# A change to a kernel

A Trainium2 kernel in raw Bass. Each change is traced through the code before it is run; then its result is given, and at the end why.

## The inputs

The reference program's inputs, by name, type and shape:

~~~text
x: float32 [1, 2048, 256]
ctx_1024: float32 [1, 1601, 256]
g_xattn: float32 [1]
g_ffn: float32 [1]
L0_xattn_Wq: float32 [256, 32]
L0_xattn_bq: float32 [32]
L0_xattn_Wk: float32 [256, 32]
L0_xattn_bk: float32 [32]
L0_xattn_Wv: float32 [256, 32]
L0_xattn_bv: float32 [32]
L0_xattn_Wo: float32 [32, 256]
L0_xattn_bo: float32 [256]
L0_ffn_router_w: float32 [256, 8]
L0_ffn_router_b: float32 [8]
L0_ffn_w1: float32 [8, 256, 1024]
L0_ffn_b1: float32 [8, 1024]
L0_ffn_w2: float32 [8, 1024, 256]
L0_ffn_b2: float32 [8, 256]
~~~

## The kernel

This version passes the check below. Parts that the changes do not touch are left out, as marked.

~~~python
from contextlib import ExitStack
import numpy as np
import concourse.bass as bass
from concourse import mybir
F32 = mybir.dt.float32
F32R = mybir.dt.float32r
BF16 = mybir.dt.bfloat16
F16 = mybir.dt.float16
I32 = mybir.dt.int32
U32 = mybir.dt.uint32
ALU = mybir.AluOpType
ACT = mybir.ActivationFunctionType
AX = mybir.AxisListType
P = 128
S = 2048
D = 256
KEYS = 1601
NH = 8
HD = 4
E = 8
TOPK = 512
FF = 1024
EPS = 1e-5
SCALE = 1.0 / np.sqrt(np.float32(D / NH))
QT = S // P
NC = 4
CT = QT // NC
CW = CT * P
NKT = -(-KEYS // P)
FULLKT = KEYS // P
KREST = KEYS - FULLKT * P
HG = 4
NG = NH // HG
KB = [(0, 512), (512, 512), (1024, 512), (1536, KREST)]
NKB = len(KB) * NG
MAXW = 401
MAXSTEP = 400
HALVES = CT * HG * 2
KROW_M = 24
BITS = 30
BIG = 4096.0
KD = D // P
NF = FF // P
NT = TOPK // P
C_ID, C_SEL, C_LOW, C_GRP = 0, 128, 256, 384
C_MASK = 512
C_HEAD = 517
C_PT = 521
C_ONE = C_PT + 2 * QT
C_ALL = C_ONE + 128
C_IOTA = C_ALL
C_END = C_IOTA + TOPK
def constants():
    c = np.zeros((P, C_END), np.float32)
    r = np.arange(P)
    c[:, C_ID:C_ID + P] = np.eye(P)
    c[:, C_SEL:C_SEL + P] = (r[:, None] == 32 * (r[None, :] // 32) + HD)
    c[:, C_LOW:C_LOW + P] = r[:, None] < r[None, :]
    c[:, C_GRP:C_GRP + P] = (r[:, None] // QT) == (r[None, :] // QT)
    part = (r % 32) // HD
    q_part = np.array([0, 0, 1, 1, 0, 2, 0, 0])[part]
    k_part = np.array([0, 1, 0, 1, 2, 0, 0, 0])[part]
    c[:, C_MASK + 0] = -1.0 * (q_part >= 1)
    c[:, C_MASK + 1] = -1.0 * (q_part >= 2)
    c[:, C_MASK + 2] = -1.0 * (k_part >= 1)
    c[:, C_MASK + 3] = -1.0 * (k_part >= 2)
    c[:, C_MASK + 4] = (r % 32 == KROW_M) | (r % 32 == KROW_M + 1)
    for hh in range(HG):
        c[:, C_HEAD + hh] = r // 32 == hh
    c[:, C_PT:C_PT + 2 * QT:2] = r[:, None]
    c[:, C_PT + 1:C_PT + 2 * QT:2] = np.arange(QT)[None, :]
    c[:, C_ONE:C_ONE + P] = 1.0
    c[:, C_IOTA:] = np.arange(TOPK)[None, :]
    bits = np.broadcast_to((1 << np.arange(BITS - 1, -1, -1)).astype(np.int32), (P, BITS))
    return c, np.ascontiguousarray(bits)
def build(nc, x, ctxt, g_x, g_f, Wq, bq, Wk, bk, Wv, bv, Wo, bo, rw, rb, w1, b1, w2, b2, cf, cbits, out, x2d):
    x_v = x.rearrange("o (p t) d -> (o p) t d", t=QT)
    out_v = out.rearrange("o (p t) d -> (o p) t d", t=QT)
    out_rows = out.rearrange("o s d -> (o s) d")
# ... lines 80 to 84 left out
    with es:
        def sb(name, shape, dt=F32):
            return es.enter_context(nc.sbuf_tensor(name, shape, dt))
        def sem(name):
            return es.enter_context(nc.semaphore(name))
        cst = sb("cst", [P, C_END])
        bits = sb("bits", [P, BITS], I32)
        ident = cst[:, C_ID:C_ID + P]
        ident_bf = sb("ident_bf", [P, P], BF16)
        low_bf = sb("low_bf", [P, P], BF16)
        grp_bf = sb("grp_bf", [P, P], BF16)
# ... lines 96 to 103 left out
        w2raw = sb("w2raw", [P, NF, D])
        w1h = sb("w1h", [P, KD, FF], F32R)
        w1l = sb("w1l", [P, KD, FF], F32R)
        w2h = sb("w2h", [P, NF, D], F32R)
        w2l = sb("w2l", [P, NF, D], F32R)
        arena = ExitStack()
        def ar(name, shape, dt=F32):
            return arena.enter_context(nc.sbuf_tensor(name, shape, dt))
# ... lines 112 to 149 left out
        with nc.sbuf_tensor("ctx_sb", [P, NKT, D], F32) as ctx_sb, nc.sbuf_tensor("ctxT", [P, KD, KEYS], F32) as ctxT:
# ... lines 151 to 156 left out
        toks = sb("toks", [P, NT, D])
# ... lines 158 to 160 left out
        h1h = sb("h1h", [P, NF, TOPK], F32R)
# ... lines 162 to 167 left out
        rsum = sb("rsum", [P, QT])
        score = sb("score", [P, E, QT])
        scoreT = sb("scoreT", [P, P])
        ge = sb("ge", [P, P])
        cand = sb("cand", [P, 1], I32)
        thr = sb("thr", [P, 1], I32)
        met = sb("met", [P, 1])
        cnt = sb("cnt", [P, 1], BF16)
        dthr = sb("dthr", [P, P])
        gteq = sb("gteq", [P, 2, E * QT], BF16)
        onesw = sb("onesw", [P, 2 * E * QT])
# ... lines 179 to 188 left out
        gall = sb("gall", [P, E, NT])
        idx_new = sb("idx_new", [P, NT], U32)
        idx_get = sb("idx_get", [P, NT], U32)
        idx_put = sb("idx_put", [P, NT], U32)
        ps = es.enter_context(nc.psum_tensor("ps", [P, 8, 512], F32))
        PV, JOB = 6, 7
        job = ps[:, JOB, :]
        s_cst, s_wts, s_gate, s_rwts, s_b1, s_b2 = [sem(n) for n in ("consts_in", "weights_in", "gates_in", "router_in", "b1_in", "b2_in")]
# ... lines 197 to 214 left out
        s_dve = sem("vector_chain")
        s_rd, s_re, s_sct, s_cnt, s_tot, s_dthr, s_thrb, s_gteq, s_rank, s_pos = [sem(n) for n in (
            "router_shifted", "router_exp", "score_transposed", "tile_counts", "expert_counts", "threshold_diag",
            "threshold_spread", "above_and_equal", "ranks", "positions")]
        s_score = sem("router_scores")
        s_oh, s_sl, s_slt, s_idx, s_idxt = [sem(n) for n in ("onehots", "slots", "slots_taken", "indices", "indices_taken")]
        s_ip, s_ig = sem("put_indices"), sem("get_indices")
        s_gat, s_tr, s_th, s_tl = sem("rows_gathered"), sem("rows_transposed"), sem("rows_high"), sem("rows_low")
        s_w1in, s_w2in, s_w1h, s_w1l, s_w2h, s_w2l = [sem(n) for n in ("w1_in", "w2_in", "w1_high", "w1_low", "w2_high", "w2_low")]
        s_W1, s_hf, s_hh, s_hl = sem("up_done"), sem("h_ready"), sem("h_high"), sem("h_low")
        s_W2, s_bi, s_eo, s_put = sem("down_done"), sem("b2_added"), sem("expert_out"), sem("rows_added")
        block = es.enter_context(nc.Block())
        def kt_rows(kt):
            return P if kt < FULLKT else KREST
        def at_least(eng, s, n):
            if isinstance(n, int) and n <= 0:
                return
            eng.wait_ge(s, n)
        def apart(eng, s, n):
            at_least(eng, s, n)
            if not isinstance(n, int):
                eng.nop(nofuse=True)
        MS = NKT - 2
        def halves_of(kt):
            return range(HALVES * min(kt, MS) // MS, HALVES * min(kt + 1, MS) // MS)
        @block.sync
        def _(sp):
            sp.sem_inc(s_x2st, 16)
            sp.dma_start(cst[:, :], cf).then_inc(s_cst, 16)
            for j in range(3):
                sp.dma_start(ctx_sb[:, 4 * j:4 * j + 4, :], ctx_v[:, 4 * j:4 * j + 4, :]).then_inc(s_ctx[j], 16)
            sp.dma_start(ctx_sb[0:KREST, FULLKT, :], ctxt[0, FULLKT * P:KEYS, :]).then_inc(s_ctx[3], 16)
            for t, w in ((wk_sb, Wk), (wq_sb, Wq), (wv_sb, Wv)):
                sp.dma_start(t[:, :, :], w.rearrange("(k p) n -> p k n", p=P)).then_inc(s_wts, 16)
            for j, b in enumerate((bq, bk, bv)):
                sp.dma_start(bias_sb[0:1, 32 * j:32 * j + 32], b.rearrange("(o n) -> o n", o=1)).then_inc(s_wts, 16)
            for c in range(NC):
                sp.dma_start(xs[:, CT * c:CT * c + CT, :], x_v[:, CT * c:CT * c + CT, :]).then_inc(s_x[c], 16)
            for j, g in enumerate((g_x, g_f)):
                sp.dma_start(gates[:, j:j + 1], g.partition_broadcast(P)).then_inc(s_gate, 16)
            sp.dma_start(bob[:, :], bo.partition_broadcast(P)).then_inc(s_gate, 16)
            sp.wait_ge(s_zero, 1)
            for h in range(NH):
                hh = h % HG
                sp.dma_start(wo_r[32 * hh:32 * hh + HD, h // HG, :], Wo[HD * h:HD * h + HD, :]).then_inc(s_rwts, 16)
            sp.dma_start(rw_sb[:, :, :], rw.rearrange("(k p) e -> p k e", p=P)).then_inc(s_rwts, 16)
            sp.dma_start(rb_sb[:, :], rb.rearrange("(e o) -> e o", o=1)).then_inc(s_rwts, 16)
            sp.dma_start(bits[:, :], cbits).then_inc(s_rwts, 16)
            sp.dma_start(b1_sb[:, :], b1.rearrange("e (f p) -> (e f) p", p=P)).then_inc(s_b1, 16)
            sp.dma_start(b2b[:, :, :], b2.rearrange("e h -> (e h)").partition_broadcast(P)).then_inc(s_b2, 16)
            sp.dma_start(w1raw[:, :, :], w1_v[:, 0, :, :]).then_inc(s_w1in, 16)
            sp.dma_start(w2raw[:, :, :], w2_v[:, 0, :, :]).then_inc(s_w2in, 16)
            with sp.Fori(0, NC) as c:
                sp.wait_ge(s_x1, 2 * c + 2)
                sp.dma_start(out_v[:, bass.ts(c, CT), :], xs[:, bass.ts(c, CT), :]).then_inc(s_out1, 16)
                sp.wait_ge(s_x2, c + 1)
                sp.dma_start(x2_v[:, bass.ts(c, CT), :], x2[:, :, :]).then_inc(s_x2st, 16)
            with sp.Fori(1, E) as e:
                sp.wait_ge(s_w1h, e)
                sp.wait_ge(s_w1l, e)
                sp.dma_start(w1raw[:, :, :], w1_v[:, bass.ds(e, 1), :, :]).then_inc(s_w1in, 16)
                sp.wait_ge(s_w2h, e)
                sp.wait_ge(s_w2l, e)
                sp.dma_start(w2raw[:, :, :], w2_v[:, bass.ds(e, 1), :, :]).then_inc(s_w2in, 16)
            sp.wait_ge(s_out1, 16 * NC)
            sp.wait_ge(s_x2st, 16 * (NC + 1))
            sp.wait_ge(s_put, 16 * NT * E)
        @block.gpsimd
        def _(pool):
# ... lines 284 to 286 left out
            nc.gpsimd.memset(wkr[:, :, :, :], 0.0)
            nc.gpsimd.memset(bqkr[:, :, :], 0.0).then_inc(s_zero, 1)
            nc.gpsimd.memset(mparts[:, :, :, :], 0.0).then_inc(s_zero, 1)
            nc.gpsimd.memset(vp[:, :, :, :, :], 0.0).then_inc(s_zero, 1)
            def rstd(c, mv, rs, s_mv, s_ve, s_rs):
                apart(pool, s_mv, c + 1)
                nc.gpsimd.tensor_scalar(rs[:, :], mv[:, :, 1], EPS, None, ALU.add).then_inc(s_ve, 1)
                apart(pool, s_ve, c + 1)
                nc.gpsimd.tensor_tensor(rs[:, :], rs[:, :], mhalfp[:, :], ALU.pow).then_inc(s_rs, 1)
            def add_bo(c):
                apart(pool, s_xn, c + 1)
                nc.gpsimd.tensor_tensor(xs[:, bass.ts(c, CT), :], xs[:, bass.ts(c, CT), :],
                                        bob[:, :].unsqueeze(1).to_broadcast([P, CT, D]), ALU.add).then_inc(s_xb, 1)
            rstd(0, mv1, rstd1, s_mv1, s_ve1, s_rs1)
            pool.wait_ge(s_bob, 1)
            add_bo(0)
            def chunk(i, last, first):
                if not last:
                    rstd(i + 1, mv1, rstd1, s_mv1, s_ve1, s_rs1)
                    add_bo(i + 1)
                if not first:
                    rstd(i - 1, mv2, rstd2, s_mv2, s_ve2, s_rs2)
# ... lines 309 to 312 left out
            rstd(NC - 1, mv2, rstd2, s_mv2, s_ve2, s_rs2)
            def w1_low(e):
                pool.wait_ge(s_w1h, e + 1)
                nc.gpsimd.tensor_tensor(w1l[:, :, :], w1raw[:, :, :], w1h[:, :, :].bitcast(F32), ALU.subtract).then_inc(s_w1l, 1)
            def w2_low(e):
                pool.wait_ge(s_w2h, e + 1)
                nc.gpsimd.tensor_tensor(w2l[:, :, :], w2raw[:, :, :], w2h[:, :, :].bitcast(F32), ALU.subtract).then_inc(s_w2l, 1)
            def gather(e):
                pool.wait_ge(s_idx, e + 1)
                nc.gpsimd.tensor_copy(idx_get[:, :], idx_new[:, :]).then_inc(s_ig, 1)
                pool.wait_ge(s_ig, e + 1)
                for t in range(NT):
                    nc.gpsimd.indirect_dma_start(
                        out=toks[:, t, :], out_offset=None, in_=x2d,
                        in_offset=bass.IndirectOffsetOnAxis(ap=idx_get[:, t:t + 1], axis=0)).then_inc(s_gat, 16)
            def scatter(e):
                for t in range(NT):
                    apart(pool, s_eo, NT * e + t + 1)
                    nc.gpsimd.indirect_dma_start(
                        out=out_rows, out_offset=bass.IndirectOffsetOnAxis(ap=idx_put[:, t:t + 1], axis=0),
                        in_=eo[:, t, :], in_offset=None, compute_op=ALU.add).then_inc(s_put, 16)
            w1_low(0)
            pool.wait_ge(s_x2st, 16 * (NC + 1))
            gather(0)
            w2_low(0)
            pool.wait_ge(s_out1, 16 * NC)
            def expert(e):
                pool.wait_ge(s_idx, e + 2)
                at_least(pool, s_put, 16 * NT * e)
                apart(pool, s_gat, 16 * NT * (e + 1))
                nc.gpsimd.tensor_copy(idx_put[:, :], idx_get[:, :]).then_inc(s_ip, 1)
                apart(pool, s_ip, e + 1)
                nc.gpsimd.tensor_copy(idx_get[:, :], idx_new[:, :]).then_inc(s_ig, 1)
                pool.wait_ge(s_ig, e + 2)
                apart(pool, s_tr, KD * (e + 1))
                for t in range(NT):
                    nc.gpsimd.indirect_dma_start(
                        out=toks[:, t, :], out_offset=None, in_=x2d,
                        in_offset=bass.IndirectOffsetOnAxis(ap=idx_get[:, t:t + 1], axis=0)).then_inc(s_gat, 16)
                w1_low(e + 1)
                scatter(e)
                w2_low(e + 1)
            expert(0)
            with pool.Fori(1, E - 1) as e:
                expert(e)
            pool.wait_ge(s_put, 16 * NT * (E - 1))
            nc.gpsimd.tensor_copy(idx_put[:, :], idx_get[:, :]).then_inc(s_ip, 1)
            pool.wait_ge(s_ip, E)
            scatter(E - 1)
        @block.scalar
        def _(act):
            act.wait_ge(s_gate, 48)
            nc.scalar.activation(tg[:, :], gates[:, :], ACT.Tanh).then_inc(s_tg, 1)
            def take(dst, src, s):
                return nc.scalar.activation(dst, src, ACT.Copy).then_inc(s, 1)
            def qk_bias(n, g, w, col, bank, s_ready, cnt_ready):
                act.wait_ge(s_ready, cnt_ready)
                at_least(act, s_rows, n - 1)
                nc.scalar.activation(xf[:, g, 0:w], ps[:, bank, 0:w], ACT.Identity,
                                     bias=biasqk[:, col:col + 1]).then_inc(s_xf, 1)
            for j in range(4):
                for k in range(KD):
# ... lines 375 to 383 left out
            def take_T(c):
                for k in range(KD):
                    act.wait_ge(s_T, KD * c + k + 1)
                    take(xnT[:, k, :], job, s_Tt)
# ... lines 388 to 390 left out
            def exps(c, g, kt, i0):
                w = kt_rows(kt)
                step = NKT * (2 * c + g) + kt
                par = (NKT * g + kt) % 2
                for hh in range(HG):
                    act.wait_ge(s_sc, HG * step + hh + 1)
                    if hh == 0:
                        at_least(act, s_pv, step - 1)
                    nc.scalar.activation(probs[0:w, par, hh, :], ps[0:w, hh % 2, :], ACT.Exp,
                                         scale=float(SCALE)).then_inc(s_ex, 1)
            def take_o(u, g):
                act.wait_ge(s_pv, NKT * (u + 1))
                take(osb[:, g, :], ps[:, PV, :], s_o)
            def take_X(c):
                for k in range(KD):
                    act.wait_ge(s_X, KD * c + k + 1)
                    take(x2T[:, k, :], job, s_Xt)
            def take_R(c):
                act.wait_ge(s_R, c + 1)
                nc.scalar.activation(lgT[:, :], ps[0:E, JOB, :], ACT.Identity, bias=rb_sb[:, :]).then_inc(s_lgT, 1)
# ... lines 411 to 436 left out
            take_o(2 * NC - 1, 1)
            def w1_high(e):
                act.wait_ge(s_w1in, 16 * (e + 1))
                take(w1h[:, :, :], w1raw[:, :, :], s_w1h)
            def w2_high(e):
                act.wait_ge(s_w2in, 16 * (e + 1))
                take(w2h[:, :, :], w2raw[:, :, :], s_w2h)
            take_X(NC - 1)
            take_R(NC - 1)
            act.wait_ge(s_rd, 1)
            nc.scalar.activation(rex[:, :, :], rex[:, :, :], ACT.Exp).then_inc(s_re, 1)
            w1_high(0)
            w2_high(0)
            def rows_high(e):
                for k in range(KD):
                    act.wait_ge(s_tr, KD * e + k + 1)
                    take(tokh[:, k, :], ps[:, 1 + k, :], s_th)
            rows_high(0)
            def expert(e, more):
                for f in range(NF):
                    n = NF * e + f
                    bank = 3 + f % 2
                    act.wait_ge(s_W1, n + 1)
                    at_least(act, s_hl, n - 1)
                    bias = b1T[:, bass.ds(n, 1)]
                    nc.scalar.activation(hf[:, f % 2, :], ps[:, bank, :], ACT.Relu, bias=bias).then_inc(s_hf, 1)
                    nc.scalar.activation(h1h[:, f, :], ps[:, bank, :], ACT.Relu, bias=bias).then_inc(s_hh, 1)
                    if f == 1:
                        if not (isinstance(e, int) and e == 0):
                            w2_high(e)
                if more:
                    rows_high(e + 1)
                    w1_high(e + 1)
                for t in range(NT):
                    n = NT * e + t
                    act.wait_ge(s_bi, n + 1)
                    if t == 0:
                        at_least(act, s_put, 16 * NT * e)
                    nc.scalar.activation(eo[:, t, :], biased[:, t % 2, :], ACT.Copy,
                                         scale=gall[:, bass.ds(e, 1), t]).then_inc(s_eo, 1)
            expert(0, True)
            with act.Fori(1, E - 1) as e:
# ... lines 479 to 481 left out
        def _(dve):
            chain = [0]
            def link(ins):
                chain[0] += 1
                ins.then_inc(s_dve, 1)
                dve.wait_ge(s_dve, chain[0])
            dve.wait_ge(s_cst, 16)
            nc.vector.tensor_copy(ident_bf[:, :], ident)
# ... lines 490 to 511 left out
            def ln_stats(c, src, st, mv, s_st, s_mv):
                for t in range(CT):
                    last = nc.vector.bn_stats(st[:, t, :], src(t))
                last.then_inc(s_st, 1)
                apart(dve, s_st, c + 1)
                for t in range(CT):
                    last = nc.vector.bn_aggr(mv[:, t, :], st[:, t, :])
                last.then_inc(s_mv, 1)
            def ln_apply(c, src, dst, mv, rs, s_rs, s_done):
                dve.wait_ge(s_rs, c + 1)
                for t in range(CT):
                    last = nc.vector.tensor_scalar(dst[:, t, :], src(t), mv[:, t, 0:1], rs[:, t:t + 1], ALU.subtract, ALU.mult)
                last.then_inc(s_done, 1)
            def xs_tile(c):
                return lambda t: xs[:, bass.ds(CT * c + t, 1), :]
            def ln1_stats(c):
                ln_stats(c, xs_tile(c), stats1, mv1, s_st1, s_mv1)
            def ln1_apply(c):
                at_least(dve, s_T, KD * c)
                ln_apply(c, xs_tile(c), xn, mv1, rstd1, s_rs1, s_xn)
            def ln2_stats(c):
                apart(dve, s_x1, 2 * c + 2)
                ln_stats(c, xs_tile(c), stats2, mv2, s_st2, s_mv2)
            def ln2_apply(c):
                dve.wait_ge(s_x2st, 16 * (c + 1))
                ln_apply(c, xs_tile(c), x2, mv2, rstd2, s_rs2, s_x2)
            def split(n, half, w, mask, dst):
                dve.wait_ge(s_xf, n + 1)
                src = xf[:, half, 0:w]
                nc.vector.tensor_copy(c1[:, 0:w], src).then_inc(s_c1, 1)
                dve.wait_ge(s_c1, n + 1)
                nc.vector.scalar_tensor_tensor(t1[:, 0:w], c1[:, 0:w], cst[:, C_MASK + mask:C_MASK + mask + 1], src,
                                               ALU.mult, ALU.add).then_inc(s_t1, 1)
                dve.wait_ge(s_t1, n + 1)
                nc.vector.tensor_copy(c2[:, 0:w], t1[:, 0:w]).then_inc(s_c2, 1)
                dve.wait_ge(s_c2, n + 1)
                nc.vector.scalar_tensor_tensor(dst, c2[:, 0:w], cst[:, C_MASK + mask + 1:C_MASK + mask + 2], t1[:, 0:w],
                                               ALU.mult, ALU.add).then_inc(s_rows, 1)
# ... lines 550 to 566 left out
            def max_half(u, j):
                dve.wait_ge(s_mm, HALVES * u + j + 1)
                b = 2 + 2 * (j % 2)
                nc.vector.tensor_reduce(mhalf[:, j:j + 1], ps[:, b:b + 2, 0:MAXW], AX.XY, ALU.max).then_inc(s_mr, 1)
            def max_parts(u):
                dve.wait_ge(s_mr, HALVES * (u + 1))
                nc.vector.tensor_reduce(nmax[:, :], mhalf[:, :].rearrange("p (n h) -> p n h", h=2), AX.X, ALU.max,
                                        negate=True).then_inc(s_nm, 1)
                dve.wait_ge(s_nm, u + 1)
                at_least(dve, s_mpl, u)
                nm = nmax[:, :].rearrange("p (t h) -> p t h", h=HG)
                nc.vector.tensor_copy(mparts[:, :, :, KROW_M], nm).then_inc(s_mhi, 1)
                dve.wait_ge(s_mhi, u + 1)
                nc.vector.tensor_tensor(mparts[:, :, :, KROW_M + 1], nm, mparts[:, :, :, KROW_M], ALU.subtract).then_inc(s_mp, 1)
            def q_full(u, c, g):
                dve.wait_ge(s_mpl, u + 1)
                at_least(dve, s_sc, HG * NKT * (u - 1))
                nc.vector.tensor_tensor(qfull[:, g, :], job, qrows[:, g, bass.ts(c, CW)], ALU.add).then_inc(s_qf, 1)
            def normalise(u, c, g):
                dve.wait_ge(s_S, u + 1)
                nc.vector.reciprocal(rec[:, :], job).then_inc(s_rec, 1)
                dve.wait_ge(s_rec, u + 1)
                nc.vector.tensor_tensor(onT[:, g, :], osb[:, g, :], rec[:, :], ALU.mult).then_inc(s_on, 1)
            def residual(c, j):
                dve.wait_ge(s_W, 2 * c + j + 1)
                dve.wait_ge(s_xb, c + 1)
                rows = xs[:, bass.ds(CT * c + 2 * j, 2), :]
                nc.vector.scalar_tensor_tensor(rows, job.rearrange("p (t d) -> p t d", t=2), tg[:, 0:1], rows,
                                               ALU.mult, ALU.add).then_inc(s_x1, 1)
            def take_L(c):
                dve.wait_ge(s_L, c + 1)
                nc.vector.tensor_copy(lg[:, bass.ts(c, CT), :], job[:, 0:CT * E].rearrange("p (t e) -> p t e", e=E)).then_inc(s_lg, 1)
# ... lines 599 to 653 left out
            dve.wait_ge(s_b1p, 1)
            nc.vector.tensor_copy(b1T[:, :], ps[:, 2, 0:E * NF]).then_inc(s_b1t, 1)
            take_L(c)
            dve.wait_ge(s_lg, NC)
# ... lines 658 to 660 left out
            nc.vector.tensor_tensor(rex[:, :, :], lg[:, :, :], rmax[:, :].unsqueeze(2).to_broadcast([P, QT, E]),
                                    ALU.subtract).then_inc(s_rd, 1)
            nc.vector.memset(thr[:, :], 0)
            nc.vector.memset(onesw[:, :], 1.0)
            nc.vector.tensor_copy(dat[:, :, :, 0:2], cst[:, C_PT:C_PT + 2 * QT].rearrange("p (t j) -> p t j", j=2)
                                  .unsqueeze(1).to_broadcast([P, E, QT, 2]))
            dve.wait_ge(s_re, 1)
            link(nc.vector.tensor_reduce(rsum[:, :], rex[:, :, :], AX.X, ALU.add))
            link(nc.vector.reciprocal(rsum[:, :], rsum[:, :]))
            nc.vector.tensor_tensor(score[:, :, :], rex[:, :, :].rearrange("p t e -> p e t"),
                                    rsum[:, :].unsqueeze(1).to_broadcast([P, E, QT]), ALU.mult).then_inc(s_score, 1)
            dve.wait_ge(s_sct, 1)
            link(nc.vector.tensor_copy(scoreT[:, :], ps[:, 0, 0:P]))
            base = chain[0]
            with dve.Fori(0, BITS) as b:
                nc.vector.tensor_tensor(cand[:, :], thr[:, :], bits[:, bass.ds(b, 1)], ALU.bitwise_or).then_inc(s_dve, 1)
                dve.wait_ge(s_dve, base + 3 * b + 1)
                nc.vector.tensor_scalar(ge[:, :], scoreT[:, :], cand[:, :].bitcast(F32), None, ALU.is_ge, ALU.add,
                                        accum_out=cnt[:, :]).then_inc(s_cnt, 1)
                dve.wait_ge(s_tot, b + 1)
                nc.vector.scalar_tensor_tensor(met[:, :], ps[:, 1, 0:1], float(TOPK), cand[:, :].bitcast(F32),
                                               ALU.is_ge, ALU.mult).then_inc(s_dve, 1)
                dve.wait_ge(s_dve, base + 3 * b + 2)
                nc.vector.tensor_tensor(thr[:, :].bitcast(F32), thr[:, :].bitcast(F32), met[:, :], ALU.max).then_inc(s_dve, 1)
                dve.wait_ge(s_dve, base + 3 * b + 3)
            chain[0] = base + 3 * BITS
            nc.vector.tensor_scalar(dthr[:, :], ident, thr[:, :].bitcast(F32), None, ALU.mult).then_inc(s_dthr, 1)
            dve.wait_ge(s_thrb, 1)
            sc_flat = score[:, :, :].rearrange("p e t -> p (e t)")
# ... lines 690 to 712 left out
            def onehots(e, ts):
                for t in ts:
                    if t == 0:
                        at_least(dve, s_sl, e)
                    ins = nc.vector.tensor_scalar(onehot[:, t, :], iota_h[:, :], pos[:, bass.ds(QT * e + t, 1)], None, ALU.is_equal)
                    if t == QT - 1:
                        ins.then_inc(s_oh, 1)
            s_slot = s_dve
            ch = chain[0]
            def slots(e):
                dve.wait_ge(s_sl, e + 1)
                nc.vector.tensor_copy(slot[:, :, :], ps[:, 0, 0:5 * NT].rearrange("p (t j) -> p t j", j=5)).then_inc(s_slt, 1)
                dve.wait_ge(s_slt, e + 1)
                at_least(dve, s_ig, e)
                nc.vector.scalar_tensor_tensor(idx_new[:, :], slot[:, :, 0], float(QT), slot[:, :, 1], ALU.mult, ALU.add).then_inc(s_idx, 1)
                nc.vector.tensor_tensor(gsum[:, :], slot[:, :, 2], slot[:, :, 3], ALU.add).then_inc(s_dve, 1)
                dve.wait_ge(s_dve, ch + 2 * e + 1)
                nc.vector.tensor_tensor(gsum[:, :], gsum[:, :], slot[:, :, 4], ALU.add).then_inc(s_dve, 1)
                dve.wait_ge(s_dve, ch + 2 * e + 2)
                nc.vector.tensor_scalar(gall[:, bass.ds(e, 1), :], gsum[:, :].unsqueeze(1), tg[:, 1:2], None, ALU.mult)
            def rows_low(e):
                for k in range(KD):
                    dve.wait_ge(s_th, KD * e + k + 1)
                    nc.vector.tensor_tensor(tokl[:, k, :], ps[:, 1 + k, :], tokh[:, k, :].bitcast(F32), ALU.subtract).then_inc(s_tl, 1)
# ... lines 737 to 742 left out
            def expert(e, more, more2):
                for f in range(NF):
                    n = NF * e + f
                    dve.wait_ge(s_hh, n + 1)
                    nc.vector.tensor_tensor(h1l[:, f, :], hf[:, f % 2, :], h1h[:, f, :].bitcast(F32), ALU.subtract).then_inc(s_hl, 1)
                    if more2:
                        onehots(e + 2, (2 * f, 2 * f + 1))
                if more:
                    rows_low(e + 1)
                if more2:
                    slots(e + 2)
                for t in range(NT):
                    n = NT * e + t
                    dve.wait_ge(s_W2, n + 1)
                    at_least(dve, s_eo, n - 1)
                    nc.vector.tensor_tensor(biased[:, t % 2, :].unsqueeze(1), ps[:, 5 + t % 2, 0:D].unsqueeze(1),
                                            b2b[:, bass.ds(e, 1), :], ALU.add).then_inc(s_bi, 1)
            expert(0, True, True)
            with dve.Fori(1, E - 2) as e:
# ... lines 762 to 765 left out
        def _(pe):
# ... lines 767 to 771 left out
            def k_project(j, g):
                lo, w = KB[j]
                n = NG * j + g
                pe.wait_ge(s_ctt, KD * (j + 1))
                at_least(pe, s_xf, n - 1)
                for k in range(KD):
                    last = mm(ps[:, 4 + g, 0:w], wkr[:, k, g, :], ctxT[:, k, lo:lo + w], start=(k == 0), stop=(k == KD - 1))
                last.then_inc(s_kp, 1)
            def transpose_xn(c, k):
                pe.wait_ge(s_xn, c + 1)
                for t in range(CT):
                    last = nc.tensor.transpose(job[:, P * t:P * t + P], xn[:, t, P * k:P * k + P], ident)
                last.then_inc(s_T, 1)
            def q_project(c, g):
                pe.wait_ge(s_Tt, KD * (c + 1))
                for k in range(KD):
                    last = mm(job, wqr[:, k, g, :], xnT[:, k, :], start=(k == 0), stop=(k == KD - 1))
                last.then_inc(s_Q, 1)
# ... lines 790 to 818 left out
            def max_scores(u, c, g, j):
                t, hh, half = j // (2 * HG), (j // 2) % HG, j % 2
                if j == 0:
                    pe.wait_ge(s_rows, NKB + u + 1)
                at_least(pe, s_mr, HALVES * u + j - 1)
                q = qrows[:, g, bass.ds(CW * c + P * t, P)]
                for b in range(2):
                    lo = MAXSTEP * (2 * half + b)
                    last = mm(ps[:, 2 + 2 * (j % 2) + b, 0:MAXW], q, kpad[:, HG * g + hh, lo:lo + MAXW], start=True, stop=True)
                last.then_inc(s_mm, 1)
            def place_max(u):
                pe.wait_ge(s_mp, u + 1)
                for t in range(CT):
                    last = mm(job[:, P * t:P * t + P], mparts[:, t, :, :].rearrange("p h r -> p (h r)"), ident_bf[:, :], start=True, stop=True)
                last.then_inc(s_mpl, 1)
            def pv(step, c, g, kt):
                w = kt_rows(kt)
                par = (NKT * g + kt) % 2
                pe.wait_ge(s_ex, HG * (step + 1))
                if kt == 0:
                    at_least(pe, s_o, 2 * c + g)
                for hh in range(HG):
                    last = mm(ps[32 * hh:32 * hh + 32, PV, :], vp[0:w, kt, g, hh, :], probs[0:w, par, hh, :],
                              start=(kt == 0), stop=(kt == NKT - 1))
                last.then_inc(s_pv, 1)
            def spread_sums(u, g):
                pe.wait_ge(s_o, u + 1)
                mm(job, cst[:, C_SEL:C_SEL + P], osb[:, g, :], start=True, stop=True).then_inc(s_S, 1)
            def wo(c, j):
                if j == 0:
                    pe.wait_ge(s_on, 2 * c + 2)
                for t in range(2):
                    for g in range(NG):
                        a = P * (2 * j + t)
                        last = mm(job[:, D * t:D * t + D], onT[:, g, a:a + P], wo_r[:, g, :], start=(g == 0), stop=(g == NG - 1))
                last.then_inc(s_W, 1)
            def transpose_x2(c, k):
                pe.wait_ge(s_x2, c + 1)
                for t in range(CT):
                    last = nc.tensor.transpose(job[:, P * t:P * t + P], x2[:, t, P * k:P * k + P], ident)
                last.then_inc(s_X, 1)
            def router(c):
                pe.wait_ge(s_Xt, KD * (c + 1))
                for k in range(KD):
                    last = mm(job[0:E, :], rw_sb[:, k, :], x2T[:, k, :], start=(k == 0), stop=(k == KD - 1))
                last.then_inc(s_R, 1)
            def transpose_logits(c):
                apart(pe, s_lgT, c + 1)
                for t in range(CT):
                    last = nc.tensor.transpose(job[:, E * t:E * t + E], lgT[:, P * t:P * t + P], cst[0:E, C_ID:C_ID + E])
                last.then_inc(s_L, 1)
# ... lines 870 to 879 left out
                def short(fn, reader, *a):
                    at_least(pe, *owner[0])
                    fn(*a)
                    owner[0] = reader
# ... lines 884 to 935 left out
            pe.wait_ge(s_b1, 16)
            nc.tensor.transpose(ps[:, 2, 0:E * NF], b1_sb[:, :], cst[0:E * NF, C_ID:C_ID + E * NF]).then_inc(s_b1p, 1)
            pe.wait_ge(s_x1, 2 * c + 2)
            transpose_x2(c, 0)
# ... lines 940 to 942 left out
            transpose_logits(c)
            pe.wait_ge(s_score, 1)
            nc.tensor.transpose(ps[:, 0, 0:P], score[:, :, :].rearrange("p e t -> p (e t)"), ident).then_inc(s_sct, 1)
            with pe.Fori(0, BITS) as b:
                pe.wait_ge(s_cnt, b + 1)
                mm(ps[:, 1, 0:1], grp_bf[:, :], cnt[:, :], start=True, stop=True).then_inc(s_tot, 1)
            pe.wait_ge(s_dthr, 1)
            mm(ps[:, 2, 0:P], cst[:, C_ONE:C_ONE + P], dthr[:, :], start=True, stop=True).then_inc(s_thrb, 1)
            pe.wait_ge(s_gteq, 1)
            mm(ps[:, 3, 0:256], low_bf[:, :], gteq[:, :, :].rearrange("p j n -> p (j n)"), start=True, stop=True)
            mm(ps[:, 4, 0:P], ones_bf[:, :], gteq[:, 0, :], start=True, stop=True).then_inc(s_rank, 1)
            pe.wait_ge(s_pos, 1)
            def fill_slots(e):
                pe.wait_ge(s_oh, e + 1)
                at_least(pe, s_slt, e)
                for s in range(NT):
                    for t in range(QT):
                        last = mm(ps[:, 0, 5 * s:5 * s + 5], onehot[:, t, P * s:P * s + P],
                                  dat[:, bass.ds(e, 1), t, :], start=(t == 0), stop=(t == QT - 1))
                last.then_inc(s_sl, 1)
            def transpose_rows(e):
                pe.wait_ge(s_gat, 16 * NT * (e + 1))
                at_least(pe, s_tl, KD * e)
                for k in range(KD):
                    for t in range(NT):
                        last = nc.tensor.transpose(ps[:, 1 + k, P * t:P * t + P], toks[:, t, P * k:P * k + P], ident)
                    last.then_inc(s_tr, 1)
            fill_slots(0)
            fill_slots(1)
            transpose_rows(0)
            def expert(e, more, more2):
                pe.wait_ge(s_w1h, e + 1)
                pe.wait_ge(s_w1l, e + 1)
                pe.wait_ge(s_th, KD * (e + 1))
                pe.wait_ge(s_tl, KD * (e + 1))
                for f in range(NF):
                    at_least(pe, s_hh, NF * e + f - 1)
                    terms = [(w, r, k) for k in range(KD) for w, r in ((w1h, tokh), (w1h, tokl), (w1l, tokh))]
                    for n, (w, r, k) in enumerate(terms):
                        last = mm(ps[:, 3 + f % 2, :], w[:, k, P * f:P * f + P], r[:, k, :], start=(n == 0), stop=(n == len(terms) - 1))
                    last.then_inc(s_W1, 1)
                if more:
                    transpose_rows(e + 1)
                if more2:
                    fill_slots(e + 2)
                pe.wait_ge(s_w2h, e + 1)
                pe.wait_ge(s_w2l, e + 1)
                for t in range(NT):
                    at_least(pe, s_bi, NT * e + t - 1)
                    for f in range(NF):
                        if t == 0:
                            pe.wait_ge(s_hl, NF * e + f + 1)
                        for n, (h, w) in enumerate(((h1h, w2h), (h1h, w2l), (h1l, w2h))):
                            last = mm(ps[:, 5 + t % 2, 0:D], h[:, f, P * t:P * t + P], w[:, f, :],
                                      start=(f == 0 and n == 0), stop=(f == NF - 1 and n == 2))
                    last.then_inc(s_W2, 1)
# ... lines 999 to 1003 left out
INS = ["x", "ctx_1024", "g_xattn", "g_ffn", "L0_xattn_Wq", "L0_xattn_bq", "L0_xattn_Wk", "L0_xattn_bk", "L0_xattn_Wv",
       "L0_xattn_bv", "L0_xattn_Wo", "L0_xattn_bo", "L0_ffn_router_w", "L0_ffn_router_b", "L0_ffn_w1", "L0_ffn_b1",
       "L0_ffn_w2", "L0_ffn_b2"]
def kernel(**inputs):
    import concourse.bacc as bacc
    from concourse.bass_utils import run_bass_kernel_spmd
    nc = bacc.Bacc("TRN2", target_bir_lowering=False, num_devices=1)
    arrays = {f"in_{n}": np.ascontiguousarray(inputs[n]) for n in INS}
    arrays["in_consts"], arrays["in_bits"] = constants()
    args = [nc.dram_tensor(n, a.shape, mybir.dt.from_np(a.dtype), kind="ExternalInput").ap() for n, a in arrays.items()]
    out = nc.dram_tensor("out", (1, S, D), F32, kind="ExternalOutput").ap()
    x2d = nc.dram_tensor("x2_rows", (S, D), F32, kind="Internal").ap()
    build(nc, *args, out, x2d)
    r = run_bass_kernel_spmd(nc, [arrays], core_ids=[0])
    return r.results[0]["out"]
~~~

## The check

Each version is built for the chip and then run in the instruction-level simulator with its race detector on. The run must end, and the outputs must be finite and agree with the reference within bounds. A version can fail by a data race, a semaphore race, a deadlock, NaN or inf, wrong values, a read of memory that it has not written, or a refusal by the build. The simulator fills memory that was never written with NaN and refuses most reads of bytes that still belong to an earlier tile.

## Change 1, to the kernel above

~~~diff
--- before.py
+++ after.py
@@ -38,9 +38,14 @@
 HALVES = CT * HG * 2
 KROW_M = 24
 BITS = 30
+DIGIT = 3
+WAYS = 1 << DIGIT
+STEPS = BITS // DIGIT
+TURNS = 2
 BIG = 4096.0
 KD = D // P
 NF = FF // P
+UP_BANKS = (3, 4)
 NT = TOPK // P
 C_ID, C_SEL, C_LOW, C_GRP = 0, 128, 256, 384
 C_MASK = 512
@@ -71,9 +76,9 @@
     c[:, C_PT + 1:C_PT + 2 * QT:2] = np.arange(QT)[None, :]
     c[:, C_ONE:C_ONE + P] = 1.0
     c[:, C_IOTA:] = np.arange(TOPK)[None, :]
-    bits = np.broadcast_to((1 << np.arange(BITS - 1, -1, -1)).astype(np.int32), (P, BITS))
-    return c, np.ascontiguousarray(bits)
-def build(nc, x, ctxt, g_x, g_f, Wq, bq, Wk, bk, Wv, bv, Wo, bo, rw, rb, w1, b1, w2, b2, cf, cbits, out, x2d):
+    digits = np.arange(WAYS)[None, :] << (DIGIT * np.arange(STEPS - 1, -1, -1))[:, None]
+    return c, np.ascontiguousarray(np.broadcast_to(digits.astype(np.int32), (P, STEPS, WAYS)))
+def build(nc, x, ctxt, g_x, g_f, Wq, bq, Wk, bk, Wv, bv, Wo, bo, rw, rb, w1, b1, w2, b2, cf, cdigits, out, x2d):
     x_v = x.rearrange("o (p t) d -> (o p) t d", t=QT)
     out_v = out.rearrange("o (p t) d -> (o p) t d", t=QT)
     out_rows = out.rearrange("o s d -> (o s) d")
@@ -88,7 +93,7 @@
         def sem(name):
             return es.enter_context(nc.semaphore(name))
         cst = sb("cst", [P, C_END])
-        bits = sb("bits", [P, BITS], I32)
+        digits = sb("digits", [P, STEPS, WAYS], I32)
         ident = cst[:, C_ID:C_ID + P]
         ident_bf = sb("ident_bf", [P, P], BF16)
         low_bf = sb("low_bf", [P, P], BF16)
@@ -168,11 +173,11 @@
         rsum = sb("rsum", [P, QT])
         score = sb("score", [P, E, QT])
         scoreT = sb("scoreT", [P, P])
-        ge = sb("ge", [P, P])
-        cand = sb("cand", [P, 1], I32)
+        ge = sb("ge", [P, WAYS, P], BF16)
+        cand = sb("cand", [P, WAYS], I32)
         thr = sb("thr", [P, 1], I32)
-        met = sb("met", [P, 1])
-        cnt = sb("cnt", [P, 1], BF16)
+        met = sb("met", [P, WAYS])
+        cnt = sb("cnt", [P, WAYS], BF16)
         dthr = sb("dthr", [P, P])
         gteq = sb("gteq", [P, 2, E * QT], BF16)
         onesw = sb("onesw", [P, 2 * E * QT])
@@ -189,6 +194,7 @@
         gall = sb("gall", [P, E, NT])
         idx_new = sb("idx_new", [P, NT], U32)
         idx_get = sb("idx_get", [P, NT], U32)
+        idx_mid = sb("idx_mid", [P, NT], U32)
         idx_put = sb("idx_put", [P, NT], U32)
         ps = es.enter_context(nc.psum_tensor("ps", [P, 8, 512], F32))
         PV, JOB = 6, 7
@@ -218,7 +224,7 @@
             "threshold_spread", "above_and_equal", "ranks", "positions")]
         s_score = sem("router_scores")
         s_oh, s_sl, s_slt, s_idx, s_idxt = [sem(n) for n in ("onehots", "slots", "slots_taken", "indices", "indices_taken")]
-        s_ip, s_ig = sem("put_indices"), sem("get_indices")
+        s_ip, s_im, s_ig = sem("put_indices"), sem("middle_indices"), sem("get_indices")
         s_gat, s_tr, s_th, s_tl = sem("rows_gathered"), sem("rows_transposed"), sem("rows_high"), sem("rows_low")
         s_w1in, s_w2in, s_w1h, s_w1l, s_w2h, s_w2l = [sem(n) for n in ("w1_in", "w2_in", "w1_high", "w1_low", "w2_high", "w2_low")]
         s_W1, s_hf, s_hh, s_hl = sem("up_done"), sem("h_ready"), sem("h_high"), sem("h_low")
@@ -259,7 +265,7 @@
                 sp.dma_start(wo_r[32 * hh:32 * hh + HD, h // HG, :], Wo[HD * h:HD * h + HD, :]).then_inc(s_rwts, 16)
             sp.dma_start(rw_sb[:, :, :], rw.rearrange("(k p) e -> p k e", p=P)).then_inc(s_rwts, 16)
             sp.dma_start(rb_sb[:, :], rb.rearrange("(e o) -> e o", o=1)).then_inc(s_rwts, 16)
-            sp.dma_start(bits[:, :], cbits).then_inc(s_rwts, 16)
+            sp.dma_start(digits[:, :, :], cdigits).then_inc(s_rwts, 16)
             sp.dma_start(b1_sb[:, :], b1.rearrange("e (f p) -> (e f) p", p=P)).then_inc(s_b1, 16)
             sp.dma_start(b2b[:, :, :], b2.rearrange("e h -> (e h)").partition_broadcast(P)).then_inc(s_b2, 16)
             sp.dma_start(w1raw[:, :, :], w1_v[:, 0, :, :]).then_inc(s_w1in, 16)
@@ -273,7 +279,7 @@
                 sp.wait_ge(s_w1h, e)
                 sp.wait_ge(s_w1l, e)
                 sp.dma_start(w1raw[:, :, :], w1_v[:, bass.ds(e, 1), :, :]).then_inc(s_w1in, 16)
-                sp.wait_ge(s_w2h, e)
+                sp.wait_ge(s_w2h, 4 * e)
                 sp.wait_ge(s_w2l, e)
                 sp.dma_start(w2raw[:, :, :], w2_v[:, bass.ds(e, 1), :, :]).then_inc(s_w2in, 16)
             sp.wait_ge(s_out1, 16 * NC)
@@ -315,16 +321,26 @@
                 pool.wait_ge(s_w1h, e + 1)
                 nc.gpsimd.tensor_tensor(w1l[:, :, :], w1raw[:, :, :], w1h[:, :, :].bitcast(F32), ALU.subtract).then_inc(s_w1l, 1)
             def w2_low(e):
-                pool.wait_ge(s_w2h, e + 1)
+                apart(pool, s_w2h, 4 * (e + 1))
                 nc.gpsimd.tensor_tensor(w2l[:, :, :], w2raw[:, :, :], w2h[:, :, :].bitcast(F32), ALU.subtract).then_inc(s_w2l, 1)
             def gather(e):
-                pool.wait_ge(s_idx, e + 1)
+                apart(pool, s_idx, e + 1)
                 nc.gpsimd.tensor_copy(idx_get[:, :], idx_new[:, :]).then_inc(s_ig, 1)
-                pool.wait_ge(s_ig, e + 1)
+                apart(pool, s_tr, KD * e)
+                apart(pool, s_ig, e + 1)
                 for t in range(NT):
                     nc.gpsimd.indirect_dma_start(
                         out=toks[:, t, :], out_offset=None, in_=x2d,
                         in_offset=bass.IndirectOffsetOnAxis(ap=idx_get[:, t:t + 1], axis=0)).then_inc(s_gat, 16)
+            def keep_put(e):
+                at_least(pool, s_put, 16 * NT * e)
+                apart(pool, s_im, e + 1)
+                nc.gpsimd.tensor_copy(idx_put[:, :], idx_mid[:, :]).then_inc(s_ip, 1)
+                apart(pool, s_ip, e + 1)
+            def keep_mid(e):
+                apart(pool, s_gat, 16 * NT * (e + 1))
+                nc.gpsimd.tensor_copy(idx_mid[:, :], idx_get[:, :]).then_inc(s_im, 1)
+                apart(pool, s_im, e + 1)
             def scatter(e):
                 for t in range(NT):
                     apart(pool, s_eo, NT * e + t + 1)
@@ -332,33 +348,28 @@
                         out=out_rows, out_offset=bass.IndirectOffsetOnAxis(ap=idx_put[:, t:t + 1], axis=0),
                         in_=eo[:, t, :], in_offset=None, compute_op=ALU.add).then_inc(s_put, 16)
             w1_low(0)
+            w2_low(0)
             pool.wait_ge(s_x2st, 16 * (NC + 1))
             gather(0)
-            w2_low(0)
+            keep_mid(0)
+            gather(1)
             pool.wait_ge(s_out1, 16 * NC)
-            def expert(e):
-                pool.wait_ge(s_idx, e + 2)
-                at_least(pool, s_put, 16 * NT * e)
-                apart(pool, s_gat, 16 * NT * (e + 1))
-                nc.gpsimd.tensor_copy(idx_put[:, :], idx_get[:, :]).then_inc(s_ip, 1)
-                apart(pool, s_ip, e + 1)
-                nc.gpsimd.tensor_copy(idx_get[:, :], idx_new[:, :]).then_inc(s_ig, 1)
-                pool.wait_ge(s_ig, e + 2)
-                apart(pool, s_tr, KD * (e + 1))
-                for t in range(NT):
-                    nc.gpsimd.indirect_dma_start(
-                        out=toks[:, t, :], out_offset=None, in_=x2d,
-                        in_offset=bass.IndirectOffsetOnAxis(ap=idx_get[:, t:t + 1], axis=0)).then_inc(s_gat, 16)
-                w1_low(e + 1)
+            def expert(e, more, more2):
+                if more:
+                    w1_low(e + 1)
+                keep_put(e)
+                if more:
+                    keep_mid(e + 1)
+                if more2:
+                    gather(e + 2)
                 scatter(e)
-                w2_low(e + 1)
-            expert(0)
-            with pool.Fori(1, E - 1) as e:
-                expert(e)
-            pool.wait_ge(s_put, 16 * NT * (E - 1))
-            nc.gpsimd.tensor_copy(idx_put[:, :], idx_get[:, :]).then_inc(s_ip, 1)
-            pool.wait_ge(s_ip, E)
-            scatter(E - 1)
+                if more:
+                    w2_low(e + 1)
+            expert(0, True, True)
+            with pool.Fori(1, E - 2) as e:
+                expert(e, True, True)
+            expert(E - 2, True, False)
+            expert(E - 1, False, False)
         @block.scalar
         def _(act):
             act.wait_ge(s_gate, 48)
@@ -438,15 +449,17 @@
             def w1_high(e):
                 act.wait_ge(s_w1in, 16 * (e + 1))
                 take(w1h[:, :, :], w1raw[:, :, :], s_w1h)
-            def w2_high(e):
+            def w2_high(e, piece):
                 act.wait_ge(s_w2in, 16 * (e + 1))
-                take(w2h[:, :, :], w2raw[:, :, :], s_w2h)
+                a = 2 * piece
+                take(w2h[:, a:a + 2, :], w2raw[:, a:a + 2, :], s_w2h)
             take_X(NC - 1)
             take_R(NC - 1)
             act.wait_ge(s_rd, 1)
             nc.scalar.activation(rex[:, :, :], rex[:, :, :], ACT.Exp).then_inc(s_re, 1)
             w1_high(0)
-            w2_high(0)
+            for piece in range(4):
+                w2_high(0, piece)
             def rows_high(e):
                 for k in range(KD):
                     act.wait_ge(s_tr, KD * e + k + 1)
@@ -455,18 +468,17 @@
             def expert(e, more):
                 for f in range(NF):
                     n = NF * e + f
-                    bank = 3 + f % 2
+                    bank = UP_BANKS[f % 2]
                     act.wait_ge(s_W1, n + 1)
                     at_least(act, s_hl, n - 1)
                     bias = b1T[:, bass.ds(n, 1)]
+                    nc.scalar.activation(h1h[:, f, :], ps[:, bank, :], ACT.Relu, bias=bias).then_inc(s_hh, 1)
                     nc.scalar.activation(hf[:, f % 2, :], ps[:, bank, :], ACT.Relu, bias=bias).then_inc(s_hf, 1)
-                    nc.scalar.activation(h1h[:, f, :], ps[:, bank, :], ACT.Relu, bias=bias).then_inc(s_hh, 1)
-                    if f == 1:
-                        if not (isinstance(e, int) and e == 0):
-                            w2_high(e)
+                    if 1 <= f <= 4 and not (isinstance(e, int) and e == 0):
+                        w2_high(e, f - 1)
                 if more:
+                    w1_high(e + 1)
                     rows_high(e + 1)
-                    w1_high(e + 1)
                 for t in range(NT):
                     n = NT * e + t
                     act.wait_ge(s_bi, n + 1)
@@ -661,6 +673,7 @@
             nc.vector.tensor_tensor(rex[:, :, :], lg[:, :, :], rmax[:, :].unsqueeze(2).to_broadcast([P, QT, E]),
                                     ALU.subtract).then_inc(s_rd, 1)
             nc.vector.memset(thr[:, :], 0)
+            nc.vector.memset(cnt[:, 0:1], float(P))
             nc.vector.memset(onesw[:, :], 1.0)
             nc.vector.tensor_copy(dat[:, :, :, 0:2], cst[:, C_PT:C_PT + 2 * QT].rearrange("p (t j) -> p t j", j=2)
                                   .unsqueeze(1).to_broadcast([P, E, QT, 2]))
@@ -672,18 +685,24 @@
             dve.wait_ge(s_sct, 1)
             link(nc.vector.tensor_copy(scoreT[:, :], ps[:, 0, 0:P]))
             base = chain[0]
-            with dve.Fori(0, BITS) as b:
-                nc.vector.tensor_tensor(cand[:, :], thr[:, :], bits[:, bass.ds(b, 1)], ALU.bitwise_or).then_inc(s_dve, 1)
+            def search_step(b):
+                nc.vector.tensor_tensor(cand[:, :].unsqueeze(1), thr[:, :].unsqueeze(1).to_broadcast([P, 1, WAYS]),
+                                        digits[:, bass.ds(b, 1), :], ALU.bitwise_or).then_inc(s_dve, 1)
                 dve.wait_ge(s_dve, base + 3 * b + 1)
-                nc.vector.tensor_scalar(ge[:, :], scoreT[:, :], cand[:, :].bitcast(F32), None, ALU.is_ge, ALU.add,
-                                        accum_out=cnt[:, :]).then_inc(s_cnt, 1)
+                for v in range(1, WAYS):
+                    last = nc.vector.tensor_scalar(ge[:, v, :], scoreT[:, :], cand[:, v:v + 1].bitcast(F32), None, ALU.is_ge, ALU.add,
+                                                   accum_out=cnt[:, v:v + 1])
+                last.then_inc(s_cnt, 1)
                 dve.wait_ge(s_tot, b + 1)
-                nc.vector.scalar_tensor_tensor(met[:, :], ps[:, 1, 0:1], float(TOPK), cand[:, :].bitcast(F32),
+                nc.vector.scalar_tensor_tensor(met[:, :], ps[:, 1, 0:WAYS], float(TOPK), cand[:, :].bitcast(F32),
                                                ALU.is_ge, ALU.mult).then_inc(s_dve, 1)
                 dve.wait_ge(s_dve, base + 3 * b + 2)
-                nc.vector.tensor_tensor(thr[:, :].bitcast(F32), thr[:, :].bitcast(F32), met[:, :], ALU.max).then_inc(s_dve, 1)
+                nc.vector.tensor_reduce(thr[:, :].bitcast(F32), met[:, :], AX.X, ALU.max).then_inc(s_dve, 1)
                 dve.wait_ge(s_dve, base + 3 * b + 3)
-            chain[0] = base + 3 * BITS
+            with dve.Fori(0, TURNS) as turn:
+                for j in range(STEPS // TURNS):
+                    search_step(STEPS // TURNS * turn + j)
+            chain[0] = base + 3 * STEPS
             nc.vector.tensor_scalar(dthr[:, :], ident, thr[:, :].bitcast(F32), None, ALU.mult).then_inc(s_dthr, 1)
             dve.wait_ge(s_thrb, 1)
             sc_flat = score[:, :, :].rearrange("p e t -> p (e t)")
@@ -743,14 +762,14 @@
             def expert(e, more, more2):
                 for f in range(NF):
                     n = NF * e + f
-                    dve.wait_ge(s_hh, n + 1)
+                    dve.wait_ge(s_hf, n + 1)
                     nc.vector.tensor_tensor(h1l[:, f, :], hf[:, f % 2, :], h1h[:, f, :].bitcast(F32), ALU.subtract).then_inc(s_hl, 1)
                     if more2:
-                        onehots(e + 2, (2 * f, 2 * f + 1))
+                        onehots(e + 2, range(3 * f, min(3 * f + 3, QT)))
+                if more2:
+                    slots(e + 2)
                 if more:
                     rows_low(e + 1)
-                if more2:
-                    slots(e + 2)
                 for t in range(NT):
                     n = NT * e + t
                     dve.wait_ge(s_W2, n + 1)
@@ -943,9 +962,10 @@
             transpose_logits(c)
             pe.wait_ge(s_score, 1)
             nc.tensor.transpose(ps[:, 0, 0:P], score[:, :, :].rearrange("p e t -> p (e t)"), ident).then_inc(s_sct, 1)
-            with pe.Fori(0, BITS) as b:
-                pe.wait_ge(s_cnt, b + 1)
-                mm(ps[:, 1, 0:1], grp_bf[:, :], cnt[:, :], start=True, stop=True).then_inc(s_tot, 1)
+            with pe.Fori(0, TURNS) as turn:
+                for j in range(STEPS // TURNS):
+                    pe.wait_ge(s_cnt, STEPS // TURNS * turn + j + 1)
+                    mm(ps[:, 1, 0:WAYS], grp_bf[:, :], cnt[:, :], start=True, stop=True).then_inc(s_tot, 1)
             pe.wait_ge(s_dthr, 1)
             mm(ps[:, 2, 0:P], cst[:, C_ONE:C_ONE + P], dthr[:, :], start=True, stop=True).then_inc(s_thrb, 1)
             pe.wait_ge(s_gteq, 1)
@@ -976,16 +996,16 @@
                 pe.wait_ge(s_th, KD * (e + 1))
                 pe.wait_ge(s_tl, KD * (e + 1))
                 for f in range(NF):
-                    at_least(pe, s_hh, NF * e + f - 1)
+                    at_least(pe, s_hf, NF * e + f - 1)
                     terms = [(w, r, k) for k in range(KD) for w, r in ((w1h, tokh), (w1h, tokl), (w1l, tokh))]
                     for n, (w, r, k) in enumerate(terms):
-                        last = mm(ps[:, 3 + f % 2, :], w[:, k, P * f:P * f + P], r[:, k, :], start=(n == 0), stop=(n == len(terms) - 1))
+                        last = mm(ps[:, UP_BANKS[f % 2], :], w[:, k, P * f:P * f + P], r[:, k, :], start=(n == 0), stop=(n == len(terms) - 1))
                     last.then_inc(s_W1, 1)
                 if more:
                     transpose_rows(e + 1)
                 if more2:
                     fill_slots(e + 2)
-                pe.wait_ge(s_w2h, e + 1)
+                pe.wait_ge(s_w2h, 4 * (e + 1))
                 pe.wait_ge(s_w2l, e + 1)
                 for t in range(NT):
                     at_least(pe, s_bi, NT * e + t - 1)
@@ -1009,7 +1029,7 @@
     from concourse.bass_utils import run_bass_kernel_spmd
     nc = bacc.Bacc("TRN2", target_bir_lowering=False, num_devices=1)
     arrays = {f"in_{n}": np.ascontiguousarray(inputs[n]) for n in INS}
-    arrays["in_consts"], arrays["in_bits"] = constants()
+    arrays["in_consts"], arrays["in_digits"] = constants()
     args = [nc.dram_tensor(n, a.shape, mybir.dt.from_np(a.dtype), kind="ExternalInput").ap() for n, a in arrays.items()]
     out = nc.dram_tensor("out", (1, S, D), F32, kind="ExternalOutput").ap()
     x2d = nc.dram_tensor("x2_rows", (S, D), F32, kind="Internal").ap()
~~~

### Trace

1. Hunks, in order.
- Constants: `DIGIT = 3`, `WAYS = 8`, `STEPS = 10`, `TURNS = 2`, `UP_BANKS = (3, 4)`. The host table becomes int32 [128, 10, 8] with SBUF tensor `digits`; `ge` is [P, 8, P] BF16, and `cand`, `met`, `cnt` get 8 columns.
- New `idx_mid` and semaphore `s_im`.
- SP: the w2 reload waits for `4 * e`.
- Pool: `gather`, `keep_put`, `keep_mid`, a reordered `expert`, and `w2_low(0)` earlier.
- ACT: `w2_high` in four pieces, h1h before hf, `w1_high` before `rows_high`.
- DVE: `memset(cnt[:, 0:1])`, `search_step`, wait on `s_hf`, onehots in threes, `slots` before `rows_low`.
- PE: search loop of 2 x 5, `s_hf` wait, banks 3 and 4 by name, `4 * (e + 1)`.

2. Digit table. Shifts are 27, 24, ..., 0, so ten steps cover bits 29 to 0. The largest entry is 7<<27 = 0x38000000, which fits int32. All candidates stay below 2^30, thus below 2.0 as fp32, with no NaN pattern. The DMA fills [128, 10, 8] from an equal shape and counts on `s_rwts` once, as `bits` did.

3. Does column 0 of the count hold a valid value? `memset(cnt[:, 0:1], float(P))` writes 128, exact in BF16, and the loop `for v in range(1, WAYS)` never touches it. The group sum is 16 x 128 = 2048 ≥ 512, so met[0] = cand[0] = thr | 0. The old `max` with thr is therefore carried by column 0, and `tensor_reduce(... ALU.max)` over 8 columns yields the largest passing candidate. Counts fall as v rises, so that is the right digit. `float(TOPK)` = 512 is an exact comparison on fp32 sums.

4. Operands. The OR takes [P,1,8] on all three sides, with thr broadcast and all int32. The pointer scalar `cand[:, v:v + 1].bitcast(F32)` is [P,1], fp32. `scalar_tensor_tensor` has one PSUM tensor, `ps[:, 1, 0:WAYS]`, and one SBUF tensor, within the rule of one PSUM tensor input stated in the Trainium skill's PSUM page. The matmul is BF16 128x128 against [P,8] into 32 bytes of bank 1. Is the BF16 accumulation newly exposed to a low-precision refusal? `cnt` was already the BF16 `accum_out` of an add; only `ge`, holding 0 or 1, narrows. Sums up to 128 are exact.

5. Search semaphores. Each step puts 3 on `s_dve`: OR, met, reduce. Step 0 waits base+1, +2, +3; turn 0, j=4 (b=4) waits base+13 to +15; turn 1, j=0 (b=5) waits base+16; b=9 ends at base+30 = `base + 3 * STEPS`. `s_cnt` rises once per step on the seventh `tensor_scalar`; PE waits 5*turn+j+1, from 1 to 10. `s_tot` matches b+1. Could PE read count columns 1 to 6 early? DVE is a strict FIFO in the Trainium skill's TensorE page, and `last.then_inc` follows those writes, so the increment stands for all seven and the memset. The next overwrite of `cnt` follows `s_tot`, and the next matmul into bank 1 follows an `s_cnt` issued after DVE's met read has completed.

6. h1h and hf swap. ACT writes h1h (`s_hh`), then hf (`s_hf`). DVE reads both after `s_hf >= n + 1`, the later of the two. PE reuses its bank after `s_hf >= NF * e + f - 1`: at f=2, e=0 that is 1, so both ACT reads of bank 3 for f=0 are over. The hf slot is guarded by `at_least(act, s_hl, n - 1)`. h1h of expert e-1 was read by PE's down matmuls, which precede the W1 that ACT waits for. Every printed wait that used `s_hh` has moved.

7. w2 pieces. a = 0, 2, 4, 6 covers all eight f. Expert 0 runs all four up front; experts 1 to 7 run one each at f=1..4, so `s_w2h` is 4(e+1) after expert e. SP waits 4e before reload e, and Pool and PE wait 4(e+1). At e=7 that is 32 in all. Overwriting w2h for e=1 at f=1 follows `s_W1 >= 10`, later in PE order than W2(0), which had waited for `s_w2l >= 1`; so neither PE nor Pool still reads it.

8. Index rotation. `gather(0)`: get=0, `s_ig`=1, `s_gat` reaches 64. `keep_mid(0)` waits 64, mid=0, `s_im`=1. `gather(1)` waits `s_idx` 2, get=1, `s_ig`=2, waits `s_tr` 2, `s_gat` reaches 128. expert(0): put=0 (`s_ip` 1); `keep_mid(1)` waits 128, mid=1; `gather(2)`: get=2, `s_tr` 4; `scatter(0)` uses put=0. expert(3): `keep_put(3)` waits `s_put` 192, put=3; mid=4; get=5. expert(6): put=6, mid=7, no gather. expert(7): `keep_put(7)` waits `s_put` 448 and `s_im` 8, put=7. Each register copy is awaited before its source is overwritten: `apart(pool, s_ip, e + 1)` precedes `keep_mid(e + 1)`.

9. Can two gathers share `s_gat` ambiguously? gather(e+2) follows `keep_mid(e + 1)`, which waits for the full 64(e+2), and also follows `s_tr` 2(e+2), after PE's own wait on that same 64(e+2). No later increment can meet it. That same `s_tr` protects toks. For accumulates into `out`, scatter(e) follows `s_put >= 64e`, as the DMA page's rule on accumulating DMAs demands.

10. Deadlock around the longer Pool lead. gather(1) needs slots(1), which needs `s_ig` 1, given by gather(0), and `s_tr` 2 from `transpose_rows(0)`, which needs only `s_gat` 64. DVE lines 737 to 742 are not printed, so their order of onehots and slots rests on the passing version. In expert(0), gather(2) needs slots(2): DVE needs `s_sl` 3 from `fill_slots(2)`, behind `transpose_rows(1)`, which needs `s_gat` 128, already issued. `s_ig` 2 is also given. Putting slots(2) ahead of rows_low(1) makes no ring, since `transpose_rows(1)` asks only for `s_tl` 2, from rows_low(0).

11. The ring through weights. ACT `w1_high(e+1)` needs SP's w1raw reload e+1, which follows w2raw reload e. That needs `s_w2l` e, from w2_low(e-1) at the end of Pool expert(e-2), and `s_w1l` e+1, from w1_low(e) at the start of Pool expert(e-1). For e=1: w2_low(0) is in the prologue, and w1_low(1) needs w1_high(1) from ACT expert(0). At e=7, w2_low(7) ends Pool expert(6) and needs w2_high pieces from ACT f=1..4, which wait on W1(7) and the w2raw reload, not on W2(7). Scatter(e) needs eo(e), whose `s_put` 64e comes from scatter(e-1), behind gather(e+1), whose inputs belong to expert e-1. No cycle appears.

12. Onehots. f=0 gives 0..2, f=5 gives 15 with the single `s_oh` increment, and f=6 and 7 give empty ranges. All 16 tiles are written once. The t=0 wait `s_sl >= e + 2` is met by fill_slots(e+1).

13. Memory. Growth is about 1.8 KB per partition, mostly `ge`. The total cannot be formed, as many allocations are left out. `cnt` is memset beside `thr`, after the same waits; whether the shifted layout puts a late buffer over one still in use cannot be read here.

14. Weighing. No printed line yields a fault. The riskiest new access is gather(e+2) overwriting `idx_get` and toks, closed by `keep_mid`'s `apart(pool, s_gat, 16 * NT * (e + 1))` and `apart(pool, s_im, e + 1)`, and by `apart(pool, s_tr, KD * e)`. What remains is layout overlap and builder limits in unseen lines. The forecast is that it should pass.

Verdict before the run: it passes the check (chance of passing: 82 in 100).

### Result

The version passed the check.

## Why change 1 passed

A near version failed with a data race:

~~~text
RaceCondition: Single-core race (core 0)
WRITE(ge) without proper synchronization with prior op WRITE(ge) which is DVE instruction #544, but this WRITE is only synchronized with DVE instructions through #543.
Prior Instruction I-2904 : DVE TensorScalarPtr wait:S[vector_chain]>=R[DVE_tmp_2901] out=[dt.float32@ge_set:[[128, 128], [1, 128]], dt.bfloat16@cnt_set+1:[[8, 128], [1, 1]]] in=[dt.float32@scoreT_set:[[128, 128], [1, 128]], dt.float32@cand_set+1:[[8, 128], [1, 1]]] op0=AluOpType.is_ge reverse0=False op1=AluOpType.add reverse1=False apply_transpose=False is_tensor_scalar_addr=False is_scalar_tensor_tensor=False is_tensor_tensor_scan=False negate_second_output=False 
[cut]
~~~

From that version to this one:

~~~diff
--- before.py
+++ after.py
@@ -174,5 +174,5 @@
         score = sb("score", [P, E, QT])
         scoreT = sb("scoreT", [P, P])
-        ge = sb("ge", [P, P])
+        ge = sb("ge", [P, WAYS, P], BF16)
         cand = sb("cand", [P, WAYS], I32)
         thr = sb("thr", [P, 1], I32)
@@ -691,5 +691,5 @@
                 dve.wait_ge(s_dve, base + 3 * b + 1)
                 for v in range(1, WAYS):
-                    last = nc.vector.tensor_scalar(ge[:, :], scoreT[:, :], cand[:, v:v + 1].bitcast(F32), None, ALU.is_ge, ALU.add,
+                    last = nc.vector.tensor_scalar(ge[:, v, :], scoreT[:, :], cand[:, v:v + 1].bitcast(F32), None, ALU.is_ge, ALU.add,
                                                    accum_out=cnt[:, v:v + 1])
                 last.then_inc(s_cnt, 1)
~~~

The easiest place to break was the search's scratch output. Each `search_step` now issues seven `tensor_scalar` instructions with no wait between them.

In the near version all seven wrote `ge[:, :]`. Its message reports a `WRITE(ge)` unsynchronised with the prior `WRITE(ge)`, DVE instruction #544, because the later write is synchronised only through #543. The prior one writes `cnt_set+1` and reads `cand_set+1`, so it is v = 1. The later one is likely v = 2.

The rule comes from the message: two writes of the same bytes by two DVE instructions need synchronization between them, such as a semaphore wait, and queue order alone is not accepted.

Here `ge[:, v, :]`, with `ge` declared `[P, WAYS, P]`, gives each v its own 128 columns. `cnt[:, v:v + 1]` and `cand[:, v:v + 1]` were already separate.

The same slice is rewritten only in the next step, after `dve.wait_ge(s_tot, b + 1)`. PE raises `s_tot` after waiting for `s_cnt`, which the last of the seven raises.

The kernel before the change wrote one `ge` per step and was protected by that same wait chain. BF16 holds the 0 and 1 written there exactly.

The trace in hindsight. The forecast was right, but the trace never closed the risk that the near version exposes. Step 5 checks `cnt` across the seven instructions and lets one increment "stand for all seven". Step 4 mentions `ge` only for its narrower type. No step asks whether the seven writes of `ge` overlap, and step 14 puts the riskiest access at the gathers.

The result settles the layout and builder doubts of step 13 for the build and the simulator, and the unprinted order in step 10, which rested on left-out lines. A run on the chip is not run.

To carry over. When one instruction is unrolled into several on the same engine with no wait between them, check every output, including a scratch output that nothing reads, for bytes that two of them write.
